# A change to a kernel

A Trainium2 kernel in Tile for eight cores. Each change is traced through the code before it is run; then its result is given, and at the end why.

## The reference

~~~python
import numpy as np
import jax
import jax.numpy as jnp
def _softmax(x, axis=-1):
    return jax.nn.softmax(x, axis=axis)
def _gelu(x):
    return jax.nn.gelu(x, approximate=True)
def _silu(x):
    return jax.nn.silu(x)
def _sigmoid(x):
    return jax.nn.sigmoid(x)
def _layernorm(x, axis=-1, eps=1e-05):
    m = jnp.mean(x, axis=axis, keepdims=True)
    v = jnp.var(x, axis=axis, keepdims=True)
    return (x - m) / jnp.sqrt(v + eps)
def _scatter_add(tgt, idx, src, axis=0):
    return tgt.at[idx].add(src)
def _segment_sum(src, seg, n):
    return jax.ops.segment_sum(src, seg, n)
kernel_name = 'mk_xattn_ffn_d1_seqx_r4_cef4a8'
def setup_float32(seed: int=0):
    np.random.seed(seed)
    _w = jnp.asarray
    def _rec_inputs():
        import jax
        import jax.numpy as jnp
        _rk = jax.random.key(0)
        x = 7.22e-05 + 1 * jax.random.normal(jax.random.fold_in(_rk, 1), (16, 256, 512), jnp.float32)
        _lenS = 256 - jax.random.randint(jax.random.fold_in(_rk, 7), (16,), 0, max(1, 256 // 4) + 1, jnp.int32)
        _lenS2 = 256 - jax.random.randint(jax.random.fold_in(_rk, 8), (16,), 0, max(1, 256 // 4) + 1, jnp.int32)
        _ctx_2048P = jax.random.normal(jax.random.fold_in(_rk, 11), (16, 16, 512), jnp.float32)
        _ctx_2048c = jax.random.dirichlet(jax.random.fold_in(_rk, 511), 0.3 * jnp.ones((16,), jnp.float32), (16, 256))
        _ctx_2048t = jnp.einsum('bsk,bkd->bsd', _ctx_2048c, _ctx_2048P)
        _ctx_2048t = _ctx_2048t * jax.lax.rsqrt(jnp.mean(jnp.square(_ctx_2048t)) + 1e-12) * 0.953939
        ctx_2048 = 4.13588e-05 + 0.999923 * (_ctx_2048t + 0.3 * jax.random.normal(jax.random.fold_in(_rk, 611), (16, 256, 512), jnp.float32))
        return (x, ctx_2048)
    x, ctx_2048 = _rec_inputs()
    def _L0_xattn_setup():
        import jax, jax.numpy as jnp
        import numpy as np
        N_HEADS = 16
        K_CH = 256 // N_HEADS
        SCALE = 1.0 / np.sqrt(K_CH)
        key = jax.random.key(0)
        ks = jax.random.split(key, 10)
        B, C, T = (4, 256, 512)
        Cout = 256
        xavier = lambda k, o, i: jax.random.uniform(k, (o, i), jnp.float32, -1.0, 1.0) * np.sqrt(6.0 / (o + i))
        return {'x': jax.random.normal(ks[0], (B, C, T), jnp.float32), 'c': jax.random.normal(ks[1], (B, C, T), jnp.float32), 'Wq': xavier(ks[2], C, C), 'bq': jnp.zeros((C,), jnp.float32), 'Wk': xavier(ks[3], C, C), 'bk': jnp.zeros((C,), jnp.float32), 'Wv': xavier(ks[4], C, C), 'bv': jnp.zeros((C,), jnp.float32), 'Wo': xavier(ks[5], Cout, C), 'bo': jnp.zeros((Cout,), jnp.float32)}
    _L0_xattn_all = _L0_xattn_setup()
    _L0_xattn_in = {k: v for k, v in _L0_xattn_all.items() if k in ('Wq', 'bq', 'Wk', 'bk', 'Wv', 'bv', 'Wo', 'bo')}
    del _L0_xattn_all
    def _L0_ffn_setup():
        import jax, jax.numpy as jnp
        import numpy as np
        RANK = 64
        SCALING = 1.0 / RANK
        TEMPERATURE = 1.0
        key = jax.random.key(0)
        k_x, k_a, k_b, k_w = jax.random.split(key, 4)
        B_, S, D = (4, 512, 512)
        E, R, O = (8, RANK, 512)
        x = jax.random.normal(k_x, (B_, S, D), dtype=jnp.float32)
        A = jax.random.normal(k_a, (E, R, D), dtype=jnp.float32) * (1.0 / np.sqrt(D))
        Bw = jax.random.normal(k_b, (E, O, R), dtype=jnp.float32) * 0.02
        Wr = jax.random.normal(k_w, (E, D), dtype=jnp.float32) * (1.0 / np.sqrt(D))
        br = jnp.zeros((E,), dtype=jnp.float32)
        return {'x': x, 'A': A, 'B': Bw, 'Wr': Wr, 'br': br}
    _L0_ffn_all = _L0_ffn_setup()
    _L0_ffn_in = {k: v for k, v in _L0_ffn_all.items() if k in ('A', 'B', 'Wr', 'br')}
    del _L0_ffn_all
    return {'x': x, 'ctx_2048': ctx_2048, 'L0_xattn_Wq': _L0_xattn_in['Wq'], 'L0_xattn_bq': _L0_xattn_in['bq'], 'L0_xattn_Wk': _L0_xattn_in['Wk'], 'L0_xattn_bk': _L0_xattn_in['bk'], 'L0_xattn_Wv': _L0_xattn_in['Wv'], 'L0_xattn_bv': _L0_xattn_in['bv'], 'L0_xattn_Wo': _L0_xattn_in['Wo'], 'L0_xattn_bo': _L0_xattn_in['bo'], 'L0_ffn_A': _L0_ffn_in['A'], 'L0_ffn_B': _L0_ffn_in['B'], 'L0_ffn_Wr': _L0_ffn_in['Wr'], 'L0_ffn_br': _L0_ffn_in['br']}
def reference_float32(x, ctx_2048, L0_xattn_Wq, L0_xattn_bq, L0_xattn_Wk, L0_xattn_bk, L0_xattn_Wv, L0_xattn_bv, L0_xattn_Wo, L0_xattn_bo, L0_ffn_A, L0_ffn_B, L0_ffn_Wr, L0_ffn_br):
    import jax
    import jax.numpy as jnp
    def _L0_xattn_ref(x, c, Wq, bq, Wk, bk, Wv, bv, Wo, bo):
        import jax, jax.numpy as jnp
        import numpy as np
        N_HEADS = 16
        K_CH = 256 // N_HEADS
        SCALE = 1.0 / np.sqrt(K_CH)
        B, C, T = x.shape
        H, K = (N_HEADS, K_CH)
        q = jnp.einsum('oc,bct->bot', Wq, x) + bq[None, :, None]
        k = jnp.einsum('oc,bct->bot', Wk, c) + bk[None, :, None]
        v = jnp.einsum('oc,bct->bot', Wv, c) + bv[None, :, None]
        q = q.reshape(B, H, K, T)
        k = k.reshape(B, H, K, -1)
        v = v.reshape(B, H, K, -1)
        scores = jnp.einsum('bhkt,bhks->bhts', q, k) * SCALE
        p = jax.nn.softmax(scores, axis=-1)
        out = jnp.einsum('bhts,bhks->bhkt', p, v)
        out = out.reshape(B, H * K, T)
        return jnp.einsum('oc,bct->bot', Wo, out) + bo[None, :, None]
    def _L0_ffn_ref(x, A, B, Wr, br):
        import jax, jax.numpy as jnp
        import numpy as np
        RANK = 64
        SCALING = 1.0 / RANK
        TEMPERATURE = 1.0
        batch, seq, d = x.shape
        E, out_dim = (B.shape[0], B.shape[1])
        x_flat = x.reshape(-1, d)
        logits = (x_flat @ Wr.T + br) / TEMPERATURE
        probs = jax.nn.softmax(logits, axis=-1)
        expert_idx = jnp.argmax(probs, axis=-1)
        expert_weight = jnp.max(probs, axis=-1)
        h = jnp.einsum('nd,erd->ner', x_flat, A)
        y = jnp.einsum('ner,eor->neo', h, B) * SCALING
        sel = jnp.take_along_axis(y, expert_idx[:, None, None], axis=1)[:, 0, :]
        out_flat = sel * expert_weight[:, None]
        return out_flat.reshape(batch, seq, out_dim)
    x = x + _L0_xattn_ref(_layernorm(x, axis=-1), ctx_2048, L0_xattn_Wq, L0_xattn_bq, L0_xattn_Wk, L0_xattn_bk, L0_xattn_Wv, L0_xattn_bv, L0_xattn_Wo, L0_xattn_bo)
    x = x + _L0_ffn_ref(_layernorm(x, axis=-1), L0_ffn_A, L0_ffn_B, L0_ffn_Wr, L0_ffn_br)
    return x
_drawn_inputs = setup_float32
def setup_float32(seed=0):
    import zlib
    import numpy as np
    out = dict(_drawn_inputs(seed))
    spreads = {'L0_xattn_bq': (0.0, 0.1),
     'L0_xattn_bk': (0.0, 0.8),
     'L0_xattn_bv': (0.0, 0.1),
     'L0_xattn_bo': (0.0, 0.1),
     'L0_ffn_br': (0.0, 0.8)}
    factors = {'L0_ffn_A': 8.0, 'L0_ffn_B': 8.0, 'L0_ffn_Wr': 8.0}
    for name, (base, spread) in spreads.items():
        noise = np.random.default_rng([zlib.crc32(name.encode()), seed]).standard_normal(out[name].shape)
        drawn = base * np.exp(spread * noise) if base else spread * noise
        out[name] = jnp.asarray(drawn.astype(out[name].dtype))
    for name, factor in factors.items():
        out[name] = (out[name] * factor).astype(out[name].dtype)
    return out
def setup_inputs():
    return {k: jnp.asarray(v).astype(jnp.bfloat16) for k, v in setup_float32(0).items()}
def reference(**inputs):
    out = reference_float32(**{k: v.astype(jnp.float32) for k, v in inputs.items()})
    return jax.tree.map(lambda v: v.astype(jnp.bfloat16), out)
~~~

## The kernel

This version passes the check below.

~~~python
from concourse import bass, masks, mybir
from concourse.libnrt import ArmIdentity
from concourse.kernels.custom_comms.operand import get_peer_info
F32 = mybir.dt.float32
BF16 = mybir.dt.bfloat16
AF = mybir.ActivationFunctionType
ALU = mybir.AluOpType
ET = mybir.EngineType
N_ARMS = 512
def input_shard_spec():
    sh = (("core_a", "core_b", "hbm"), None, None)
    return {"x": sh, "ctx_2048": sh}
def arm_routes():
    ids = [ArmIdentity(k, n=N_ARMS) for k in range(N_ARMS)]
    pa_of = {(a.node_id_4, a.logical): a.pa for a in ids}
    routes = {}
    for a in ids:
        base = a.logical - a.logical % 8
        dst = pa_of[(a.node_id_4, base)]
        peer = get_peer_info(a.pa, dst)
        counts = []
        for r in range(1, 8):
            counts.append(get_peer_info(pa_of[(a.node_id_4, base + r)], dst).peer_dma_mask.bit_count())
        routes[int(a)] = (a.logical % 8, peer, counts)
    return routes
def kernel(tc, ins, outs):
    nc = tc.nc
    x, ctx = ins["x"], ins["ctx_2048"]
    out = outs[0]
    out_v = out[:, :, :].rearrange("(r b) (c p) t -> b c p r t", b=2, p=128)
    routes = arm_routes()
    with (
        tc.sbuf_pool(name="const", bufs=1) as cp,
        tc.sbuf_pool(name="work", bufs=2) as wp,
        tc.sbuf_pool(name="pexp", bufs=6) as pp,
        tc.psum_pool(name="ps", bufs=1) as ps_all,
    ):
        recv = [[cp.tile([128, 8, 512], BF16, name=f"recv{b}{c}") for c in range(2)] for b in range(2)]
        x_sb = [cp.tile([128, 2, 512], BF16, name=f"x{b}") for b in range(2)]
        c_sb = [cp.tile([128, 2, 512], BF16, name=f"c{b}") for b in range(2)]
        w_n = {n: cp.tile([128, 2, 256], BF16, name=f"wn_{n}") for n in "qkvo"}
        a_n = cp.tile([128, 4, 512], BF16, name="a_n")
        b_n = cp.tile([128, 4, 8, 64], BF16, name="b_n")
        wr_n = cp.tile([8, 512], BF16, name="wr_n")
        rows = {n: cp.tile([1, 256], BF16, name=f"row_{n}") for n in "qkvo"}
        row_br = cp.tile([1, 8], BF16, name="row_br")
        def ld(eng, dst, src):
            eng.dma_start(out=dst, in_=src)
        def wsrc(n):
            return ins[f"L0_xattn_W{n}"][:, :].rearrange("(j p) c -> p j c", p=128)
        def csrc(t, b):
            return t[b, :, :].rearrange("(j p) t -> p j t", p=128)
        def row(n):
            return ins[f"L0_xattn_b{n}"][:].rearrange("(a c) -> a c", a=1)
        ld(nc.sync, x_sb[0][:, 0], csrc(x, 0)[:, 0])
        ld(nc.scalar, x_sb[0][:, 1], csrc(x, 0)[:, 1])
        ld(nc.sync, w_n["k"][:], wsrc("k"))
        ld(nc.scalar, w_n["q"][:], wsrc("q"))
        ld(nc.sync, c_sb[0][:], csrc(ctx, 0))
        ld(nc.sync, rows["k"][:], row("k"))
        ld(nc.sync, rows["q"][:], row("q"))
        ld(nc.sync, w_n["v"][:], wsrc("v"))
        ld(nc.sync, c_sb[1][:], csrc(ctx, 1))
        ld(nc.sync, x_sb[1][:], csrc(x, 1))
        ld(nc.sync, w_n["o"][:], wsrc("o"))
        for n in "vo":
            ld(nc.sync, rows[n][:], row(n))
        ld(nc.sync, a_n[:], ins["L0_ffn_A"][:, :, :].rearrange("e r d -> (e r) d").rearrange("(k p) d -> p k d", p=128))
        ld(nc.sync, wr_n[:], ins["L0_ffn_Wr"][:, :])
        ld(nc.sync, row_br[:], ins["L0_ffn_br"][:].rearrange("(a c) -> a c", a=1))
        bsrc = ins["L0_ffn_B"][:, :, :].rearrange("e (k p) r -> k p e r", p=128)
        for k in range(4):
            ld(nc.sync, b_n[:, k], bsrc[k])
        warm = cp.tile([128, 512], BF16, name="warm")
        nc.vector.memset(warm[:], 0.0)
        one_row = cp.tile([1, 128], BF16, name="one_row")
        nc.vector.memset(one_row[:], 1.0)
        neg_half = cp.tile([128, 2], F32, name="neg_half")
        nc.vector.memset(neg_half[:], -0.5)
        ident = cp.tile([128, 128], BF16, name="ident")
        masks.make_identity(nc, ident[:])
        head_mask = cp.tile([128, 8], F32, name="head_mask")
        nc.gpsimd.memset(head_mask[:], 1.0)
        nc.gpsimd.affine_select(out=head_mask[:], in_=head_mask[:], compare_op=ALU.is_ge, fill=0.0,
                                base=0, pattern=[[-16, 8]], channel_multiplier=1)
        nc.gpsimd.affine_select(out=head_mask[:], in_=head_mask[:], compare_op=ALU.is_ge, fill=0.0,
                                base=15, pattern=[[16, 8]], channel_multiplier=-1)
        iota8 = cp.tile([128, 8], F32, name="iota8")
        nc.gpsimd.iota(iota8[:], pattern=[[1, 8]], base=0, channel_multiplier=0, allow_small_or_imprecise_dtypes=True)
        wT = {n: cp.tile([128, 2, 256], BF16, name=f"wT_{n}") for n in "qkvo"}
        aT = cp.tile([128, 4, 512], BF16, name="aT")
        bT = cp.tile([128, 4, 512], BF16, name="bT")
        wrT = cp.tile([128, 4, 8], BF16, name="wrT")
        bias_all = cp.tile([128, 2, 2], F32, name="bias_all")
        bias_qk = {"k": bias_all[:, 0], "q": bias_all[:, 1]}
        bv_col = cp.tile([128, 2], BF16, name="bv_col")
        bo_col = cp.tile([128, 2], F32, name="bo_col")
        br_bc = cp.tile([128, 8], F32, name="br_bc")
        v_sb = [cp.tile([128, 4, 16, 17], BF16, name=f"v{b}") for b in range(2)]
        for b in range(2):
            nc.gpsimd.memset(v_sb[b][:, :, :, 16:17], 1.0)
        kz = [[cp.tile([128, 512], BF16, name=f"kz{b}_{h}") for h in range(16)] for b in range(2)]
        q_sb = [[cp.tile([128, 512], BF16, name=f"q{b}{g}") for g in range(2)] for b in range(2)]
        k_sb = [[cp.tile([128, 512], BF16, name=f"k{b}{g}") for g in range(2)] for b in range(2)]
        xn1 = [cp.tile([128, 2, 512], BF16, name=f"xn{b}") for b in range(2)]
        o_sb = [[cp.tile([128, 512], BF16, name=f"osb{b}{c}") for c in range(2)] for b in range(2)]
        attnT = [[cp.tile([128, 512], BF16, name=f"attnT{b}{g}") for g in range(2)] for b in range(2)]
        def bank(i, shape, dt=F32):
            key = "_".join(str(v) for v in shape)
            return ps_all.tile(shape, dt, name=f"bank{i}_{key}_{'f' if dt == F32 else 'b'}", offset=2048 * i)
        def m_ps(shape, dt=F32):
            return bank(7, shape, dt)
        def o_psum(shape, dt=F32):
            return bank(6, shape, dt)
        def dummy(ps, n):
            for _ in range(n):
                nc.tensor.matmul(ps, warm[:, 0:128], warm[:, 0:ps.shape[1]], start=True, stop=True)
        def prep_w(n, eng, bk=7):
            ps = bank(bk, [128, 2, 256], BF16)
            for cc in range(2):
                for oc in range(2):
                    nc.tensor.transpose(ps[:, cc, oc * 128:(oc + 1) * 128], w_n[n][:, oc, cc * 128:(cc + 1) * 128], ident[:])
            eng(wT[n][:], ps[:])
        def prep_bias(bk):
            ps = bank(bk, [128, 2, 2])
            for i, n in enumerate("kq"):
                for g in range(2):
                    nc.tensor.matmul(ps[:, i, g:g + 1], rows[n][:, g * 128:(g + 1) * 128], one_row[:, 0:1], start=True, stop=True)
            nc.scalar.copy(bias_all[:], ps[:])
        def prep_bo():
            ps = m_ps([128, 2])
            for g in range(2):
                nc.tensor.matmul(ps[:, g:g + 1], rows["v"][:, g * 128:(g + 1) * 128], one_row[:, 0:1], start=True, stop=True)
            nc.vector.tensor_copy(bv_col[:], ps[:])
        def prep_bo2():
            ps = m_ps([128, 2])
            for g in range(2):
                sl = slice(g * 128, (g + 1) * 128)
                nc.tensor.matmul(ps[:, g:g + 1], rows["o"][:, sl], one_row[:, 0:1], start=True, stop=False)
                for cc in range(2):
                    nc.tensor.matmul(ps[:, g:g + 1], wT["o"][:, cc, sl], bv_col[:, cc:cc + 1], start=False, stop=cc == 1)
            nc.vector.tensor_copy(bo_col[:], ps[:])
        def prep_a(dc):
            ps = m_ps([128, 512], BF16)
            for k in range(4):
                nc.tensor.transpose(ps[:, k * 128:(k + 1) * 128], a_n[:, k, dc * 128:(dc + 1) * 128], ident[:])
            nc.vector.tensor_copy(aT[:, dc], ps[:])
        def prep_b(ec):
            ps = m_ps([128, 512], BF16)
            for k in range(4):
                nc.tensor.transpose(ps[:, k * 128:(k + 1) * 128], b_n[:, k, 2 * ec:2 * ec + 2, :].rearrange("p e r -> p (e r)"), ident[:])
            nc.vector.tensor_copy(bT[:, ec], ps[:])
        def prep_wr():
            ps = m_ps([128, 4, 8], BF16)
            for dc in range(4):
                nc.tensor.transpose(ps[:, dc], wr_n[:, dc * 128:(dc + 1) * 128], ident[0:8, 0:8])
            nc.vector.tensor_copy(wrT[:], ps[:])
            ps = m_ps([128, 8])
            nc.tensor.matmul(ps[:], one_row[:], row_br[:], start=True, stop=True)
            nc.vector.tensor_copy(br_bc[:], ps[:])
        def rstd(mv, n):
            r = wp.tile([128, n], F32, name=f"rstd{n}")
            nc.vector.tensor_scalar(r[:], mv[:, :, 1], 1e-5, None, ALU.add)
            nc.gpsimd.tensor_tensor(r[:], r[:], neg_half[:, 0:n], ALU.pow)
            return r
        ln = {}
        def ln1_stats(b):
            st6 = wp.tile([128, 2, 6], F32, name="ln_st2")
            mv = wp.tile([128, 2, 2], F32, name="ln_mv2")
            for j in range(2):
                nc.vector.bn_stats(st6[:, j], x_sb[b][:, j])
            for j in range(2):
                nc.vector.bn_aggr(mv[:, j], st6[:, j])
            ln[b] = (mv, rstd(mv, 2))
        def ln1_apply(b):
            mv, r = ln[b]
            for j in range(2):
                nc.vector.tensor_scalar(xn1[b][:, j], x_sb[b][:, j], mv[:, j, 0:1], r[:, j:j + 1], ALU.subtract, ALU.mult)
        def proj_mm(n, b, g, ps, cc):
            src = c_sb[b] if n == "k" else xn1[b]
            nc.tensor.matmul(ps, wT[n][:, cc, g * 128:(g + 1) * 128], src[:, cc], start=cc == 0, stop=cc == 1)
        def proj_evac(n, b, g, ps):
            dst = (k_sb if n == "k" else q_sb)[b][g]
            nc.vector.tensor_scalar(dst[:], ps, bias_qk[n][:, g:g + 1], None, ALU.add)
        held = {}
        def proj_a(n, b, g):
            held["p"] = m_ps([128, 512])
            proj_mm(n, b, g, held["p"][:], 0)
        def proj_b(n, b, g):
            proj_mm(n, b, g, held["p"][:], 1)
            proj_evac(n, b, g, held["p"][:])
        def mk_kz(b, hs, eng):
            for h in hs:
                eng.tensor_scalar(kz[b][h][:], k_sb[b][h // 8][:], head_mask[:, h % 8:h % 8 + 1], 0.0, ALU.mult, ALU.add)
        def proj_v(b, s, bk=7):
            ps = bank(bk, [128, 256])
            for cc in range(2):
                nc.tensor.matmul(ps[:], c_sb[b][:, cc, s * 128:(s + 1) * 128], wT["v"][:, cc], start=cc == 0, stop=cc == 1)
            nc.vector.tensor_copy(v_sb[b][:, s, :, 0:16], ps[:].rearrange("p (h k) -> p h k", k=16))
        tiles = [(b, h, sp) for b in range(2) for h in range(16) for sp in range(2)]
        st = {}
        def emit_qk(i):
            b, h, sp = tiles[i]
            ps = bank(2 * (i % 3), [128, 2, 512])
            for i2 in range(2):
                s = sp * 2 + i2
                nc.tensor.matmul(ps[:, i2], kz[b][h][:, s * 128:(s + 1) * 128], q_sb[b][h // 8][:], start=True, stop=True)
            return ps
        def emit_exp(ps):
            pt = pp.tile([128, 2, 512], BF16, name="p_exp")
            nc.scalar.activation(pt[:], ps[:], AF.Exp, scale=0.25)
            return pt
        def emit_pv(i, pt):
            b, h, sp = tiles[i]
            j = h % 4
            if j == 0 and sp == 0:
                st["o"] = o_psum([128, 4, 4, 17])
            o_ps = st["o"]
            for i2 in range(2):
                s = sp * 2 + i2
                for t in range(4):
                    nc.tensor.matmul(o_ps[:, t, j], pt[:, i2, t * 128:(t + 1) * 128], v_sb[b][:, s, h],
                                     start=(j == 0 and s == 0 and t == 0), stop=(j == 3 and s == 3 and t == 3),
                                     skip_group_check=True)
            if i == len(tiles) - 3:
                normalise(h // 4, slice(0, 3))
            elif i == len(tiles) - 1:
                normalise(h // 4, slice(3, 4))
            elif j == 3 and sp == 1:
                normalise(h // 4, slice(0, 4))
        def normalise(g, js):
            if g % 2 == 0:
                st["an"] = wp.tile([128, 4, 2, 4, 16], BF16, name="attn_n")
            n = js.stop - js.start
            rd = wp.tile([128, 4, n], F32, name=f"rden{n}")
            nc.vector.reciprocal(rd[:], st["o"][:, :, js, 16])
            nc.vector.tensor_tensor(st["an"][:, :, g % 2, js], st["o"][:, :, js, 0:16],
                                    rd[:].unsqueeze(3).to_broadcast([128, 4, n, 16]), ALU.mult)
        def attn_T(ps, ts):
            an = st["an"]
            for k, t in enumerate(ts):
                nc.tensor.transpose(ps[:, k * 128:(k + 1) * 128], an[:, t].rearrange("p g h k -> p (g h k)"), ident[:])
        def attn_T_job(b, g):
            ps = m_ps([128, 512], BF16)
            attn_T(ps, range(4))
            nc.vector.tensor_copy(attnT[b][g][:], ps[:])
        T = [[dict() for _ in range(2)] for _ in range(2)]
        def wo_mm(b, oc, g, ps, start):
            nc.tensor.matmul(ps, wT["o"][:, g, oc * 128:(oc + 1) * 128], attnT[b][g][:], start=start, stop=g == 1)
        def ln2_stats(d, src):
            st6 = wp.tile([128, 1, 6], F32, name="ln_st1")
            mv = wp.tile([128, 1, 2], F32, name="ln_mv1")
            nc.vector.bn_stats(st6[:, 0], src)
            nc.vector.bn_aggr(mv[:, 0], st6[:, 0])
            d["mv"] = mv
        def xc_T(d, ps, dcs):
            for k, dc in enumerate(dcs):
                nc.tensor.transpose(ps[:, k * 128:(k + 1) * 128], d["xc"][:, dc * 128:(dc + 1) * 128], ident[:])
            if "xT" not in d:
                d["xT"] = wp.tile([128, 512], BF16, name="xT")
        def logits(d, ps):
            logits_mm(d, ps)
            logits_evac(d, ps)
            argmax(d)
        def logits_mm(d, ps):
            for dc in range(4):
                nc.tensor.matmul(ps, d["xT"][:, dc * 128:(dc + 1) * 128], wrT[:, dc], start=dc == 0, stop=dc == 3)
        def logits_evac(d, ps):
            d["lg"] = wp.tile([128, 8], F32, name="lg")
            nc.vector.scalar_tensor_tensor(d["lg"][:], ps, d["r"][:], br_bc[:], ALU.mult, ALU.add)
        def argmax(d):
            lg = d["lg"]
            mx = wp.tile([128, 8], F32, name="mx")
            nc.vector.max(mx[:], lg[:])
            ix = wp.tile([128, 8], mybir.dt.uint32, name="ix")
            nc.vector.max_index(ix[:], mx[:], lg[:])
            d["oh"] = wp.tile([128, 8], F32, name="oh")
            nc.vector.tensor_scalar(d["oh"][:], iota8[:], ix[:, 0:1], None, ALU.is_equal)
            nmx = wp.tile([128, 1], F32, name="nmx")
            nc.vector.tensor_scalar(nmx[:], mx[:, 0:1], -1.0, None, ALU.mult)
            d["nmx"] = nmx
        def weight(d):
            ex = wp.tile([128, 8], F32, name="ex")
            sm = wp.tile([128, 1], F32, name="sm")
            nc.scalar.activation(ex[:], d["lg"][:], AF.Exp, bias=d["nmx"][:], accum_out=sm[:])
            d["sm"] = sm
        def weight2(d):
            w = wp.tile([128, 1], F32, name="wgt")
            nc.vector.reciprocal(w[:], d["sm"][:])
            nc.vector.tensor_scalar(w[:], w[:], d["r"][:], 1.0 / 64.0, ALU.mult, ALU.mult)
            d["w"] = w
        def a_mm(d, ps, dcs):
            for dc in dcs:
                nc.tensor.matmul(ps, d["xT"][:, dc * 128:(dc + 1) * 128], aT[:, dc], start=dc == 0, stop=dc == 3)
        def mask_h(d, psh, es):
            if "hm" not in d:
                d["hm"] = wp.tile([128, 512], BF16, name="hm")
                d["hT"] = wp.tile([128, 512], BF16, name="hT")
            n = es.stop - es.start
            cs = slice(es.start * 64, es.stop * 64)
            nc.vector.tensor_tensor(d["hm"][:, cs].rearrange("p (e r) -> p e r", r=64),
                                    psh[:, cs].rearrange("p (e r) -> p e r", r=64),
                                    d["oh"][:, es].unsqueeze(2).to_broadcast([128, n, 64]), ALU.mult)
        def hm_T(d, ps, ecs):
            for k, ec in enumerate(ecs):
                nc.tensor.transpose(ps[:, k * 128:(k + 1) * 128], d["hm"][:, ec * 128:(ec + 1) * 128], ident[:])
        def y_mm(d, ps, ecs):
            for ec in ecs:
                nc.tensor.matmul(ps, d["hT"][:, ec * 128:(ec + 1) * 128], bT[:, ec], start=ec == 0, stop=ec == 3)
        def final(d, b, oc, ps):
            nc.vector.scalar_tensor_tensor(o_sb[b][oc][:], ps, d["w"][:], d["x2"][:], ALU.mult, ALU.add)
        def t0_wo_a(oc):
            d = T[0][oc]
            d["ps"] = m_ps([128, 512])
            wo_mm(0, oc, 0, d["ps"][:], True)
        def t0_wo_b(oc):
            d = T[0][oc]
            wo_mm(0, oc, 1, d["ps"][:], False)
            d["x2"] = wp.tile([128, 512], F32, name="x2")
            nc.vector.scalar_tensor_tensor(d["x2"][:], d["ps"][:], bo_col[:, oc:oc + 1], x_sb[0][:, oc], ALU.add, ALU.add)
            ln2_stats(d, d["x2"][:])
            d["r"] = rstd(d["mv"], 1)
            d["xc"] = wp.tile([128, 512], BF16, name="xc")
            nc.vector.tensor_scalar(d["xc"][:], d["x2"][:], d["mv"][:, 0, 0:1], None, ALU.subtract)
        def t0_T(oc):
            d = T[0][oc]
            ps = m_ps([128, 512], BF16)
            xc_T(d, ps, range(4))
            nc.vector.tensor_copy(d["xT"][:], ps[:])
        def t0_lg(oc):
            logits(T[0][oc], m_ps([128, 8])[:])
        def t0_a(oc, dc):
            d = T[0][oc]
            if dc == 0:
                d["psh"] = m_ps([128, 512])
            a_mm(d, d["psh"][:], [dc])
            if dc == 3:
                mask_h(d, d["psh"][:], slice(0, 8))
        def t0_hT(oc):
            d = T[0][oc]
            ps = m_ps([128, 512], BF16)
            hm_T(d, ps, range(4))
            nc.vector.tensor_copy(d["hT"][:], ps[:])
        def t0_y(oc, ec):
            d = T[0][oc]
            if ec == 0:
                d["psy"] = m_ps([128, 512])
            y_mm(d, d["psy"][:], [ec])
            if ec == 3:
                weight2(d)
                final(d, 0, oc, d["psy"][:])
        def arms():
            for arm in tc.SwitchCoreId([ET.Pool, ET.SP], n=N_ARMS):
                yield routes[int(arm)]
        def remote(cc, peer, b, c, rank, sem):
            cc.remote_dma(recv[b][c][:, rank], o_sb[b][c][:], remote_sem=sem, pid=peer.peer_pid,
                          routing_id=peer.peer_routing_id, dma_engine_mask=peer.peer_dma_mask)
        GROUPS = [[1, 2], [3, 4], [5, 6], [7]]
        def send_mid(cc, b, c, sem, entry=False):
            rv = recv[b][c]
            for rank, peer, masks_of in arms():
                if rank == 0:
                    if entry:
                        cc.wait_entry_barrier(synchronizes=[rv[:]])
                    nc.sync.dma_start(out=out_v[b, c][:, 0], in_=o_sb[b][c][:])
                    cc.wait_inc(sem, sum(masks_of), acquire=[rv[:]])
                    nc.sync.dma_start(out=out_v[b, c][:, 1:8], in_=rv[:, 1:8])
                else:
                    remote(cc, peer, b, c, rank, sem)
        def send_last(cc, b, sems):
            for rank, peer, masks_of in arms():
                for c in range(2):
                    rv = recv[b][c]
                    if rank == 0:
                        nc.sync.dma_start(out=out_v[b, c][:, 0], in_=o_sb[b][c][:])
                        for i, g in enumerate(GROUPS):
                            sl = slice(g[0], g[-1] + 1)
                            cc.wait_inc(sems[4 * c + i], sum(masks_of[r - 1] for r in g), acquire=[rv[:, sl]])
                            nc.sync.dma_start(out=out_v[b, c][:, sl], in_=rv[:, sl])
                    else:
                        i = [rank in g for g in GROUPS].index(True)
                        remote(cc, peer, b, c, rank, sems[4 * c + i])
        shared = [recv[b][c][:] for b in range(2) for c in range(2)]
        with (
            tc.collective(replica_groups=[list(range(8))], shared_outs=shared, sems=10) as cc,
            tc.manual_schedule(engines={ET.PE, ET.Activation, ET.DVE, ET.Pool, ET.SP}),
        ):
            sems = cc.sems
            dps = o_psum([128, 512])
            dummy(dps[:], 5)
            ln1_stats(0)
            prep_w("k", nc.scalar.copy, 7)
            prep_w("q", nc.scalar.copy, 5)
            dummy(dps[:], 1)
            prep_bias(3)
            kps = bank(4, [128, 512])
            for c2 in range(2):
                proj_mm("k", 0, 0, kps[:], c2)
            ln1_apply(0)
            nc.vector.tensor_scalar(kz[0][0][:], kps[:], bias_qk["k"][:, 0:1], head_mask[:, 0:1], ALU.add, ALU.mult)
            prep_w("v", nc.scalar.copy, 7)
            dummy(dps[:], 1)
            qps = [bank(2, [128, 256]), bank(3, [128, 256])]
            for i in range(2):
                for c2 in range(2):
                    nc.tensor.matmul(qps[i][:], wT["q"][:, c2, 0:128], xn1[0][:, c2, i * 256:(i + 1) * 256], start=c2 == 0, stop=c2 == 1)
            nc.vector.tensor_scalar(q_sb[0][0][:, 0:256], qps[0][:], bias_qk["q"][:, 0:1], None, ALU.add)
            nc.scalar.activation(q_sb[0][0][:, 256:512], qps[1][:], AF.Identity, bias=bias_qk["q"][:, 0:1])
            nc.scalar.activation(k_sb[0][0][:], kps[:], AF.Identity, bias=bias_qk["k"][:, 0:1])
            mk_kz(0, range(1, 8), nc.gpsimd)
            proj_v(0, 0, 5)
            proj_v(0, 1, 4)
            L = lambda f, *a: (lambda: f(*a))
            jobs = {
                1: [L(proj_v, 0, 2)], 2: [L(proj_v, 0, 3)],
                3: [L(proj_a, "k", 0, 1)], 4: [L(proj_b, "k", 0, 1), L(mk_kz, 0, range(8, 16), nc.gpsimd)],
                5: [L(proj_a, "q", 0, 1)], 6: [L(proj_b, "q", 0, 1)],
                7: [L(prep_w, "o", nc.vector.tensor_copy)], 8: [prep_bo], 9: [prep_bo2],
                10: [L(proj_a, "k", 1, 0)], 11: [L(proj_b, "k", 1, 0)],
                12: [L(proj_a, "k", 1, 1), L(ln1_stats, 1)], 13: [L(proj_b, "k", 1, 1), L(mk_kz, 1, range(16), nc.gpsimd)],
                15: [L(ln1_apply, 1)],
                16: [L(prep_a, 0)], 17: [L(prep_a, 1)], 18: [L(attn_T_job, 0, 0)],
                19: [L(proj_a, "q", 1, 0)], 20: [L(proj_b, "q", 1, 0)],
                21: [L(proj_a, "q", 1, 1)], 22: [L(proj_b, "q", 1, 1)],
                23: [L(proj_v, 1, 0)], 24: [L(proj_v, 1, 1)], 25: [L(proj_v, 1, 2)], 26: [L(proj_v, 1, 3)],
                27: [L(prep_a, 2)], 28: [L(prep_a, 3)],
                29: [L(prep_b, 0)], 30: [L(prep_b, 1)], 31: [L(prep_b, 2)], 32: [L(prep_b, 3)], 33: [prep_wr],
                34: [L(attn_T_job, 0, 1)],
                35: [L(t0_wo_a, 0)], 36: [L(t0_wo_b, 0)], 37: [L(t0_wo_a, 1)], 38: [L(t0_wo_b, 1)],
                39: [L(t0_T, 0)], 40: [L(t0_T, 1)], 41: [L(t0_lg, 0)],
                42: [L(t0_a, 0, 0)], 43: [L(t0_a, 0, 1), L(weight, T[0][0])], 44: [L(t0_a, 0, 2)], 45: [L(t0_a, 0, 3)], 46: [L(t0_hT, 0)],
                47: [L(t0_y, 0, 0)], 48: [L(t0_y, 0, 1)], 49: [L(t0_y, 0, 2)], 50: [L(t0_y, 0, 3), L(send_mid, cc, 0, 0, sems[0], True)],
                51: [L(attn_T_job, 1, 0)], 52: [L(t0_lg, 1)],
                53: [L(t0_a, 1, 0)], 54: [L(t0_a, 1, 1), L(weight, T[0][1])], 55: [L(t0_a, 1, 2)], 56: [L(t0_a, 1, 3)], 57: [L(t0_hT, 1)],
                58: [L(t0_y, 1, 0)], 59: [L(t0_y, 1, 1)], 60: [L(t0_y, 1, 2)], 61: [L(t0_y, 1, 3), L(send_mid, cc, 0, 1, sems[1])],
            }
            n = len(tiles)
            pts = {}
            for i in range(n):
                pts[i] = emit_exp(emit_qk(i))
                for job in jobs.pop(i, []):
                    job()
                if i >= 2:
                    emit_pv(i - 2, pts.pop(i - 2))
            assert not jobs, jobs
            D = T[1]
            for oc in range(2):
                D[oc]["ps"] = bank(2 + oc, [128, 512])
                nc.tensor.matmul(D[oc]["ps"][:], ident[:], x_sb[1][:, oc], start=True, stop=False)
                wo_mm(1, oc, 0, D[oc]["ps"][:], False)
            emit_pv(n - 2, pts[n - 2])
            dps = bank(5, [128, 512])
            dummy(dps[:], 2)
            emit_pv(n - 1, pts[n - 1])
            dummy(dps[:], 2)
            ah = [bank(7, [128, 256], BF16), bank(4, [128, 256], BF16)]
            for i in range(2):
                attn_T(ah[i], range(2 * i, 2 * i + 2))
            nc.scalar.copy(attnT[1][1][:, 0:256], ah[0][:])
            nc.vector.tensor_copy(attnT[1][1][:, 256:512], ah[1][:])
            dummy(dps[:], 1)
            for oc in range(2):
                wo_mm(1, oc, 1, D[oc]["ps"][:], False)
            dummy(dps[:], 5)
            for oc in range(2):
                d = D[oc]
                ln2_stats(d, d["ps"][:])
                nm = wp.tile([128, 1], F32, name="nmean")
                nc.vector.tensor_scalar(nm[:], d["mv"][:, 0, 0:1], -1.0, None, ALU.mult)
                d["r"] = rstd(d["mv"], 1)
                d["xc"] = wp.tile([128, 512], BF16, name="xc")
                nc.scalar.activation(d["xc"][:], d["ps"][:], AF.Identity, bias=nm[:])
            for oc in range(2):
                d = D[oc]
                xh = [bank((0, 4)[oc], [128, 256], BF16), bank((1, 7)[oc], [128, 256], BF16)]
                for i in range(2):
                    xc_T(d, xh[i], range(2 * i, 2 * i + 2))
                nc.scalar.copy(d["xT"][:, 0:256], xh[0][:])
                nc.vector.tensor_copy(d["xT"][:, 256:512], xh[1][:])
                if oc == 0:
                    dummy(dps[:], 1)
            for oc in range(2):
                d = D[oc]
                d["x2"] = wp.tile([128, 512], F32, name="x2")
                nc.scalar.activation(d["x2"][:], d["ps"][:], AF.Identity, bias=bo_col[:, oc:oc + 1])
            lps = bank(6, [128, 8])
            logits(D[0], lps[:])
            psh = [bank(5, [128, 512]), bank(0, [128, 512])]
            a_mm(D[0], psh[0][:], range(4))
            lps = bank(6, [128, 8])
            logits_mm(D[1], lps[:])
            weight(D[0])
            mask_h(D[0], psh[0][:], slice(0, 4))
            mask_h(D[0], psh[0][:], slice(4, 8))
            ha = [bank(1, [128, 256], BF16), bank(4, [128, 256], BF16)]
            hm_T(D[0], ha[0], range(0, 2))
            nc.scalar.copy(D[0]["hT"][:, 0:256], ha[0][:])
            a_mm(D[1], psh[1][:], range(0, 2))
            logits_evac(D[1], lps[:])
            hm_T(D[0], ha[1], range(2, 4))
            nc.vector.tensor_copy(D[0]["hT"][:, 256:512], ha[1][:])
            a_mm(D[1], psh[1][:], range(2, 4))
            argmax(D[1])
            weight(D[1])
            psy = [bank(7, [128, 512]), bank(5, [128, 512])]
            y_mm(D[0], psy[0][:], range(4))
            weight2(D[0])
            mask_h(D[1], psh[1][:], slice(0, 4))
            mask_h(D[1], psh[1][:], slice(4, 8))
            final(D[0], 1, 0, psy[0][:])
            ha = [bank(2, [128, 256], BF16), bank(3, [128, 256], BF16)]
            for i in range(2):
                hm_T(D[1], ha[i], range(2 * i, 2 * i + 2))
                nc.scalar.copy(D[1]["hT"][:, 256 * i:256 * i + 256], ha[i][:])
            y_mm(D[1], psy[1][:], range(4))
            weight2(D[1])
            final(D[1], 1, 1, psy[1][:])
            send_last(cc, 1, sems[2:10])
~~~

## The check

Each version is built for the chip and then run in the instruction-level simulator with its race detector on. The run must end, and the outputs must be finite and agree with the reference within bounds. A version can fail by a data race, a semaphore race, a deadlock, NaN or inf, wrong values, a read of memory that it has not written, or a refusal by the build. The simulator fills memory that was never written with NaN and refuses most reads of bytes that still belong to an earlier tile. Tile gives a tile its slot at its first write; tiles of one tag take their slots in the order in which the code first writes them, while other ready work may be reordered; a deadlock over slots is found when the kernel is built. The race detector takes semaphore waits and drains, with what follows from them, as order. Queue order serves between TensorE's matmuls and transposes, except in the row-tile case below; on another engine it does not order a compute instruction's write after an earlier compute instruction's read, whatever the distance. It also counts as data races, when nothing orders them, two engines on one PSUM bank and 32-partition quadrant, reads included; two matmuls from different row tiles of one tiling mode into one bank and quadrant; and two Pool instructions in which different Q7 cores both read or both write the same 16 partitions, the cores being counted from each operand's start partition. A wait on an engine's compute instruction covers its earlier compute instructions. Most reads of SBUF or PSUM bytes last written under another tensor's name are refused, padding included.

## Change 1, to the kernel above

~~~diff
--- before.py
+++ after.py
@@ -155,6 +155,7 @@
             for dc in range(4):
                 nc.tensor.transpose(ps[:, dc], wr_n[:, dc * 128:(dc + 1) * 128], ident[0:8, 0:8])
             nc.vector.tensor_copy(wrT[:], ps[:])
+        def prep_br():
             ps = m_ps([128, 8])
             nc.tensor.matmul(ps[:], one_row[:], row_br[:], start=True, stop=True)
             nc.vector.tensor_copy(br_bc[:], ps[:])
@@ -179,16 +180,14 @@
         def proj_mm(n, b, g, ps, cc):
             src = c_sb[b] if n == "k" else xn1[b]
             nc.tensor.matmul(ps, wT[n][:, cc, g * 128:(g + 1) * 128], src[:, cc], start=cc == 0, stop=cc == 1)
-        def proj_evac(n, b, g, ps):
+        def proj(n, b, g, half):
+            cs = slice(256 * half, 256 * half + 256)
+            src = c_sb[b] if n == "k" else xn1[b]
             dst = (k_sb if n == "k" else q_sb)[b][g]
-            nc.vector.tensor_scalar(dst[:], ps, bias_qk[n][:, g:g + 1], None, ALU.add)
-        held = {}
-        def proj_a(n, b, g):
-            held["p"] = m_ps([128, 512])
-            proj_mm(n, b, g, held["p"][:], 0)
-        def proj_b(n, b, g):
-            proj_mm(n, b, g, held["p"][:], 1)
-            proj_evac(n, b, g, held["p"][:])
+            ps = m_ps([128, 256])
+            for cc in range(2):
+                nc.tensor.matmul(ps[:], wT[n][:, cc, g * 128:(g + 1) * 128], src[:, cc, cs], start=cc == 0, stop=cc == 1)
+            nc.vector.tensor_scalar(dst[:, cs], ps[:], bias_qk[n][:, g:g + 1], None, ALU.add)
         def mk_kz(b, hs, eng):
             for h in hs:
                 eng.tensor_scalar(kz[b][h][:], k_sb[b][h // 8][:], head_mask[:, h % 8:h % 8 + 1], 0.0, ALU.mult, ALU.add)
@@ -232,9 +231,13 @@
             if g % 2 == 0:
                 st["an"] = wp.tile([128, 4, 2, 4, 16], BF16, name="attn_n")
             n = js.stop - js.start
+            src = st["o"]
+            if n == 4:
+                src = wp.tile([128, 4, 4, 17], F32, name="o_raw")
+                nc.vector.tensor_copy(src[:], st["o"][:])
             rd = wp.tile([128, 4, n], F32, name=f"rden{n}")
-            nc.vector.reciprocal(rd[:], st["o"][:, :, js, 16])
-            nc.vector.tensor_tensor(st["an"][:, :, g % 2, js], st["o"][:, :, js, 0:16],
+            nc.vector.reciprocal(rd[:], src[:, :, js, 16])
+            nc.vector.tensor_tensor(st["an"][:, :, g % 2, js], src[:, :, js, 0:16],
                                     rd[:].unsqueeze(3).to_broadcast([128, 4, n, 16]), ALU.mult)
         def attn_T(ps, ts):
             an = st["an"]
@@ -289,39 +292,41 @@
             nc.vector.reciprocal(w[:], d["sm"][:])
             nc.vector.tensor_scalar(w[:], w[:], d["r"][:], 1.0 / 64.0, ALU.mult, ALU.mult)
             d["w"] = w
-        def a_mm(d, ps, dcs):
+        def a_mm(d, ps, half, dcs):
             for dc in dcs:
-                nc.tensor.matmul(ps, d["xT"][:, dc * 128:(dc + 1) * 128], aT[:, dc], start=dc == 0, stop=dc == 3)
-        def mask_h(d, psh, es):
+                nc.tensor.matmul(ps, d["xT"][:, dc * 128:(dc + 1) * 128], aT[:, dc, 256 * half:256 * half + 256],
+                                 start=dc == 0, stop=dc == 3)
+        def mask_h(d, ps, half):
             if "hm" not in d:
                 d["hm"] = wp.tile([128, 512], BF16, name="hm")
                 d["hT"] = wp.tile([128, 512], BF16, name="hT")
-            n = es.stop - es.start
-            cs = slice(es.start * 64, es.stop * 64)
-            nc.vector.tensor_tensor(d["hm"][:, cs].rearrange("p (e r) -> p e r", r=64),
-                                    psh[:, cs].rearrange("p (e r) -> p e r", r=64),
-                                    d["oh"][:, es].unsqueeze(2).to_broadcast([128, n, 64]), ALU.mult)
+            nc.vector.tensor_tensor(d["hm"][:, 256 * half:256 * half + 256].rearrange("p (e r) -> p e r", r=64),
+                                    ps.rearrange("p (e r) -> p e r", r=64),
+                                    d["oh"][:, 4 * half:4 * half + 4].unsqueeze(2).to_broadcast([128, 4, 64]), ALU.mult)
         def hm_T(d, ps, ecs):
             for k, ec in enumerate(ecs):
                 nc.tensor.transpose(ps[:, k * 128:(k + 1) * 128], d["hm"][:, ec * 128:(ec + 1) * 128], ident[:])
-        def y_mm(d, ps, ecs):
+        def y_mm(d, ps, cs, ecs):
             for ec in ecs:
-                nc.tensor.matmul(ps, d["hT"][:, ec * 128:(ec + 1) * 128], bT[:, ec], start=ec == 0, stop=ec == 3)
-        def final(d, b, oc, ps):
-            nc.vector.scalar_tensor_tensor(o_sb[b][oc][:], ps, d["w"][:], d["x2"][:], ALU.mult, ALU.add)
-        def t0_wo_a(oc):
+                nc.tensor.matmul(ps, d["hT"][:, ec * 128:(ec + 1) * 128], bT[:, ec, cs], start=ec == 0, stop=ec == 3)
+        def final(d, b, oc, ps, cs):
+            nc.vector.scalar_tensor_tensor(o_sb[b][oc][:, cs], ps, d["w"][:], d["x2"][:, cs], ALU.mult, ALU.add)
+        HALF = [slice(0, 256), slice(256, 512)]
+        FULL = slice(0, 512)
+        def t0_wo(oc, half):
             d = T[0][oc]
-            d["ps"] = m_ps([128, 512])
-            wo_mm(0, oc, 0, d["ps"][:], True)
-        def t0_wo_b(oc):
-            d = T[0][oc]
-            wo_mm(0, oc, 1, d["ps"][:], False)
-            d["x2"] = wp.tile([128, 512], F32, name="x2")
-            nc.vector.scalar_tensor_tensor(d["x2"][:], d["ps"][:], bo_col[:, oc:oc + 1], x_sb[0][:, oc], ALU.add, ALU.add)
-            ln2_stats(d, d["x2"][:])
-            d["r"] = rstd(d["mv"], 1)
-            d["xc"] = wp.tile([128, 512], BF16, name="xc")
-            nc.vector.tensor_scalar(d["xc"][:], d["x2"][:], d["mv"][:, 0, 0:1], None, ALU.subtract)
+            cs = HALF[half]
+            ps = m_ps([128, 256])
+            for g in range(2):
+                nc.tensor.matmul(ps[:], wT["o"][:, g, oc * 128:(oc + 1) * 128], attnT[0][g][:, cs], start=g == 0, stop=g == 1)
+            if half == 0:
+                d["x2"] = wp.tile([128, 512], F32, name="x2")
+            nc.vector.scalar_tensor_tensor(d["x2"][:, cs], ps[:], bo_col[:, oc:oc + 1], x_sb[0][:, oc, cs], ALU.add, ALU.add)
+            if half == 1:
+                ln2_stats(d, d["x2"][:])
+                d["r"] = rstd(d["mv"], 1)
+                d["xc"] = wp.tile([128, 512], BF16, name="xc")
+                nc.vector.tensor_scalar(d["xc"][:], d["x2"][:], d["mv"][:, 0, 0:1], None, ALU.subtract)
         def t0_T(oc):
             d = T[0][oc]
             ps = m_ps([128, 512], BF16)
@@ -329,26 +334,27 @@
             nc.vector.tensor_copy(d["xT"][:], ps[:])
         def t0_lg(oc):
             logits(T[0][oc], m_ps([128, 8])[:])
-        def t0_a(oc, dc):
+        def t0_a(oc, half, part):
             d = T[0][oc]
-            if dc == 0:
-                d["psh"] = m_ps([128, 512])
-            a_mm(d, d["psh"][:], [dc])
-            if dc == 3:
-                mask_h(d, d["psh"][:], slice(0, 8))
+            if part == 0:
+                d["psh"] = m_ps([128, 256])
+            a_mm(d, d["psh"][:], half, range(2 * part, 2 * part + 2))
+            if part == 1:
+                mask_h(d, d["psh"][:], half)
         def t0_hT(oc):
             d = T[0][oc]
             ps = m_ps([128, 512], BF16)
             hm_T(d, ps, range(4))
             nc.vector.tensor_copy(d["hT"][:], ps[:])
-        def t0_y(oc, ec):
+        def t0_y(oc, half, part):
             d = T[0][oc]
-            if ec == 0:
-                d["psy"] = m_ps([128, 512])
-            y_mm(d, d["psy"][:], [ec])
-            if ec == 3:
-                weight2(d)
-                final(d, 0, oc, d["psy"][:])
+            if part == 0:
+                d["psy"] = m_ps([128, 256])
+            y_mm(d, d["psy"][:], HALF[half], range(2 * part, 2 * part + 2))
+            if part == 1:
+                if half == 0:
+                    weight2(d)
+                final(d, 0, oc, d["psy"][:], HALF[half])
         def arms():
             for arm in tc.SwitchCoreId([ET.Pool, ET.SP], n=N_ARMS):
                 yield routes[int(arm)]
@@ -409,39 +415,39 @@
             nc.scalar.activation(k_sb[0][0][:], kps[:], AF.Identity, bias=bias_qk["k"][:, 0:1])
             mk_kz(0, range(1, 8), nc.gpsimd)
             proj_v(0, 0, 5)
-            proj_v(0, 1, 4)
+            proj_v(0, 1, 6)
             L = lambda f, *a: (lambda: f(*a))
             jobs = {
                 1: [L(proj_v, 0, 2)], 2: [L(proj_v, 0, 3)],
-                3: [L(proj_a, "k", 0, 1)], 4: [L(proj_b, "k", 0, 1), L(mk_kz, 0, range(8, 16), nc.gpsimd)],
-                5: [L(proj_a, "q", 0, 1)], 6: [L(proj_b, "q", 0, 1)],
+                3: [L(proj, "k", 0, 1, 0)], 4: [L(proj, "k", 0, 1, 1), L(mk_kz, 0, range(8, 16), nc.gpsimd)],
+                5: [L(proj, "q", 0, 1, 0)], 6: [L(proj, "q", 0, 1, 1)],
                 7: [L(prep_w, "o", nc.vector.tensor_copy)], 8: [prep_bo], 9: [prep_bo2],
-                10: [L(proj_a, "k", 1, 0)], 11: [L(proj_b, "k", 1, 0)],
-                12: [L(proj_a, "k", 1, 1), L(ln1_stats, 1)], 13: [L(proj_b, "k", 1, 1), L(mk_kz, 1, range(16), nc.gpsimd)],
-                15: [L(ln1_apply, 1)],
-                16: [L(prep_a, 0)], 17: [L(prep_a, 1)], 18: [L(attn_T_job, 0, 0)],
-                19: [L(proj_a, "q", 1, 0)], 20: [L(proj_b, "q", 1, 0)],
-                21: [L(proj_a, "q", 1, 1)], 22: [L(proj_b, "q", 1, 1)],
-                23: [L(proj_v, 1, 0)], 24: [L(proj_v, 1, 1)], 25: [L(proj_v, 1, 2)], 26: [L(proj_v, 1, 3)],
-                27: [L(prep_a, 2)], 28: [L(prep_a, 3)],
-                29: [L(prep_b, 0)], 30: [L(prep_b, 1)], 31: [L(prep_b, 2)], 32: [L(prep_b, 3)], 33: [prep_wr],
-                34: [L(attn_T_job, 0, 1)],
-                35: [L(t0_wo_a, 0)], 36: [L(t0_wo_b, 0)], 37: [L(t0_wo_a, 1)], 38: [L(t0_wo_b, 1)],
-                39: [L(t0_T, 0)], 40: [L(t0_T, 1)], 41: [L(t0_lg, 0)],
-                42: [L(t0_a, 0, 0)], 43: [L(t0_a, 0, 1), L(weight, T[0][0])], 44: [L(t0_a, 0, 2)], 45: [L(t0_a, 0, 3)], 46: [L(t0_hT, 0)],
-                47: [L(t0_y, 0, 0)], 48: [L(t0_y, 0, 1)], 49: [L(t0_y, 0, 2)], 50: [L(t0_y, 0, 3), L(send_mid, cc, 0, 0, sems[0], True)],
-                51: [L(attn_T_job, 1, 0)], 52: [L(t0_lg, 1)],
-                53: [L(t0_a, 1, 0)], 54: [L(t0_a, 1, 1), L(weight, T[0][1])], 55: [L(t0_a, 1, 2)], 56: [L(t0_a, 1, 3)], 57: [L(t0_hT, 1)],
-                58: [L(t0_y, 1, 0)], 59: [L(t0_y, 1, 1)], 60: [L(t0_y, 1, 2)], 61: [L(t0_y, 1, 3), L(send_mid, cc, 0, 1, sems[1])],
+                10: [L(proj, "k", 1, 0, 0), L(ln1_stats, 1)], 11: [L(proj, "k", 1, 0, 1)],
+                12: [L(proj, "k", 1, 1, 0)], 13: [L(proj, "k", 1, 1, 1), L(mk_kz, 1, range(16), nc.gpsimd)],
+                14: [prep_wr], 15: [prep_br, L(ln1_apply, 1)],
+                16: [L(prep_a, 0)], 17: [L(prep_a, 1)], 18: [L(prep_a, 2)], 19: [L(attn_T_job, 0, 0)],
+                20: [L(proj, "q", 1, 0, 0)], 21: [L(proj, "q", 1, 0, 1)],
+                22: [L(proj, "q", 1, 1, 0)], 23: [L(proj, "q", 1, 1, 1)],
+                24: [L(proj_v, 1, 0)], 25: [L(proj_v, 1, 1)], 26: [L(proj_v, 1, 2)], 27: [L(proj_v, 1, 3)],
+                28: [L(prep_a, 3)], 29: [L(prep_b, 0)], 30: [L(prep_b, 1)], 32: [L(prep_b, 2)], 34: [L(prep_b, 3)],
+                35: [L(attn_T_job, 0, 1)],
+                36: [L(t0_wo, 0, 0)], 37: [L(t0_wo, 0, 1)], 38: [L(t0_wo, 1, 0)], 39: [L(t0_wo, 1, 1)],
+                40: [L(t0_T, 0)], 41: [L(t0_lg, 0)], 42: [L(t0_T, 1)],
+                43: [L(t0_a, 0, 0, 0)], 44: [L(t0_a, 0, 0, 1), L(weight, T[0][0])], 45: [L(t0_a, 0, 1, 0)], 46: [L(t0_a, 0, 1, 1)],
+                47: [L(t0_lg, 1)], 48: [L(t0_hT, 0)],
+                49: [L(t0_y, 0, 0, 0)], 50: [L(t0_y, 0, 0, 1)], 51: [L(t0_y, 0, 1, 0)], 52: [L(t0_y, 0, 1, 1), L(send_mid, cc, 0, 0, sems[0], True)],
+                53: [L(t0_a, 1, 0, 0)], 54: [L(t0_a, 1, 0, 1), L(weight, T[0][1])], 55: [L(t0_a, 1, 1, 0)], 56: [L(t0_a, 1, 1, 1)],
+                57: [L(attn_T_job, 1, 0)], 58: [L(t0_hT, 1)],
+                59: [L(t0_y, 1, 0, 0)], 60: [L(t0_y, 1, 0, 1)], 61: [L(t0_y, 1, 1, 0)], 62: [L(t0_y, 1, 1, 1), L(send_mid, cc, 0, 1, sems[1])],
             }
             n = len(tiles)
             pts = {}
             for i in range(n):
                 pts[i] = emit_exp(emit_qk(i))
+                if i >= 2:
+                    emit_pv(i - 2, pts.pop(i - 2))
                 for job in jobs.pop(i, []):
                     job()
-                if i >= 2:
-                    emit_pv(i - 2, pts.pop(i - 2))
             assert not jobs, jobs
             D = T[1]
             for oc in range(2):
@@ -449,10 +455,9 @@
                 nc.tensor.matmul(D[oc]["ps"][:], ident[:], x_sb[1][:, oc], start=True, stop=False)
                 wo_mm(1, oc, 0, D[oc]["ps"][:], False)
             emit_pv(n - 2, pts[n - 2])
+            emit_pv(n - 1, pts[n - 1])
             dps = bank(5, [128, 512])
-            dummy(dps[:], 2)
-            emit_pv(n - 1, pts[n - 1])
-            dummy(dps[:], 2)
+            dummy(dps[:], 1)
             ah = [bank(7, [128, 256], BF16), bank(4, [128, 256], BF16)]
             for i in range(2):
                 attn_T(ah[i], range(2 * i, 2 * i + 2))
@@ -461,7 +466,7 @@
             dummy(dps[:], 1)
             for oc in range(2):
                 wo_mm(1, oc, 1, D[oc]["ps"][:], False)
-            dummy(dps[:], 5)
+            dummy(dps[:], 4)
             for oc in range(2):
                 d = D[oc]
                 ln2_stats(d, d["ps"][:])
@@ -470,49 +475,48 @@
                 d["r"] = rstd(d["mv"], 1)
                 d["xc"] = wp.tile([128, 512], BF16, name="xc")
                 nc.scalar.activation(d["xc"][:], d["ps"][:], AF.Identity, bias=nm[:])
-            for oc in range(2):
-                d = D[oc]
-                xh = [bank((0, 4)[oc], [128, 256], BF16), bank((1, 7)[oc], [128, 256], BF16)]
-                for i in range(2):
-                    xc_T(d, xh[i], range(2 * i, 2 * i + 2))
-                nc.scalar.copy(d["xT"][:, 0:256], xh[0][:])
-                nc.vector.tensor_copy(d["xT"][:, 256:512], xh[1][:])
-                if oc == 0:
-                    dummy(dps[:], 1)
-            for oc in range(2):
+            def x2_evac(oc):
                 d = D[oc]
                 d["x2"] = wp.tile([128, 512], F32, name="x2")
                 nc.scalar.activation(d["x2"][:], d["ps"][:], AF.Identity, bias=bo_col[:, oc:oc + 1])
+            xh = [[bank(0, [128, 256], BF16), bank(1, [128, 256], BF16)], [bank(4, [128, 256], BF16), bank(7, [128, 256], BF16)]]
+            x2_evac(0)
+            for oc in range(2):
+                for i in range(2):
+                    xc_T(D[oc], xh[oc][i], range(2 * i, 2 * i + 2))
+                    (nc.vector.tensor_copy, nc.scalar.copy)[oc](D[oc]["xT"][:, HALF[i]], xh[oc][i][:])
+                if oc == 0:
+                    dummy(dps[:], 1)
             lps = bank(6, [128, 8])
             logits(D[0], lps[:])
-            psh = [bank(5, [128, 512]), bank(0, [128, 512])]
-            a_mm(D[0], psh[0][:], range(4))
+            weight(D[0])
+            psh = [[bank(5, [128, 256]), bank(0, [128, 256])], [bank(4, [128, 256]), bank(7, [128, 256])]]
+            ha = [[bank(1, [128, 256], BF16), bank(2, [128, 256], BF16)], None]
+            for i in range(2):
+                a_mm(D[0], psh[0][i][:], i, range(4))
+                mask_h(D[0], psh[0][i][:], i)
             lps = bank(6, [128, 8])
             logits_mm(D[1], lps[:])
-            weight(D[0])
-            mask_h(D[0], psh[0][:], slice(0, 4))
-            mask_h(D[0], psh[0][:], slice(4, 8))
-            ha = [bank(1, [128, 256], BF16), bank(4, [128, 256], BF16)]
-            hm_T(D[0], ha[0], range(0, 2))
-            nc.scalar.copy(D[0]["hT"][:, 0:256], ha[0][:])
-            a_mm(D[1], psh[1][:], range(0, 2))
+            a_mm(D[1], psh[1][0][:], 0, range(4))
             logits_evac(D[1], lps[:])
-            hm_T(D[0], ha[1], range(2, 4))
-            nc.vector.tensor_copy(D[0]["hT"][:, 256:512], ha[1][:])
-            a_mm(D[1], psh[1][:], range(2, 4))
+            for i in range(2):
+                hm_T(D[0], ha[0][i], range(2 * i, 2 * i + 2))
+                (nc.scalar.copy, nc.vector.tensor_copy)[i](D[0]["hT"][:, HALF[i]], ha[0][i][:])
+            a_mm(D[1], psh[1][1][:], 1, range(4))
+            x2_evac(1)
             argmax(D[1])
             weight(D[1])
-            psy = [bank(7, [128, 512]), bank(5, [128, 512])]
-            y_mm(D[0], psy[0][:], range(4))
+            psy = [bank(6, [128, 512]), bank(5, [128, 512])]
+            y_mm(D[0], psy[0][:], FULL, range(4))
+            mask_h(D[1], psh[1][0][:], 0)
             weight2(D[0])
-            mask_h(D[1], psh[1][:], slice(0, 4))
-            mask_h(D[1], psh[1][:], slice(4, 8))
-            final(D[0], 1, 0, psy[0][:])
-            ha = [bank(2, [128, 256], BF16), bank(3, [128, 256], BF16)]
+            mask_h(D[1], psh[1][1][:], 1)
+            final(D[0], 1, 0, psy[0][:], FULL)
+            ha[1] = [bank(0, [128, 256], BF16), bank(3, [128, 256], BF16)]
             for i in range(2):
-                hm_T(D[1], ha[i], range(2 * i, 2 * i + 2))
-                nc.scalar.copy(D[1]["hT"][:, 256 * i:256 * i + 256], ha[i][:])
-            y_mm(D[1], psy[1][:], range(4))
+                hm_T(D[1], ha[1][i], range(2 * i, 2 * i + 2))
+                nc.scalar.copy(D[1]["hT"][:, HALF[i]], ha[1][i][:])
+            y_mm(D[1], psy[1][:], FULL, range(4))
             weight2(D[1])
-            final(D[1], 1, 1, psy[1][:])
+            final(D[1], 1, 1, psy[1][:], FULL)
             send_last(cc, 1, sems[2:10])
~~~

### Trace

1. The diff in order.
 - `prep_wr` is split; `prep_br` is a separate job on bank 7.
 - `proj_a`/`proj_b` become `proj(n, b, g, half)`: `m_ps([128, 256])`, columns 256·half of `k_sb`/`q_sb`.
 - `normalise` gains tag `o_raw`, [128,4,4,17] F32, when `n == 4`.
 - `a_mm`, `mask_h`, `y_mm`, `final`, `t0_wo`, `t0_a` and `t0_y` work by column halves.
 - `proj_v(0, 1, ...)` moves from bank 4 to bank 6.
 - The job table is renumbered: `attn_T_job` at 19, 35, 57 (was 18, 34, 51).
 - In the main loop `emit_pv(i - 2, ...)` now runs before the jobs of trip i.
 - The tail has fewer dummies, `x2_evac`, and new banks for `psh`, `ha`, `psy`.

2. `proj`. Trip 3 writes columns 0:256 of `k_sb[0][1]`, trip 4 columns 256:512, then `mk_kz(0, range(8, 16))` reads the whole tile. Tile 16 (h = 8) is the first to use those, at trip 16. For q, trips 5 and 6 fill `q_sb[0][1]`, also before 16. For batch 1, `k` is written at 10 to 13, `kz` at 13, `ln1_stats` at 10, `ln1_apply` at 15, `q` at 20 to 23, `proj_v` at 24 to 27; tile 32 comes at trip 32. All bytes have a writer first. `proj_mm` survives for the prologue.

3. Bank 6 for `proj_v(0, 1, 6)`. The bank held `dps` of `o_psum([128, 512])`, whose last dummy precedes. `o_psum([128, 4, 4, 17])` is first written by `emit_pv(0)` at trip 2, after the copy out of `proj_v` is written. The uses follow one another, and a slot changes hands only after its accessors.

4. `o_raw`. `nc.vector.tensor_copy(src[:], st["o"][:])` has one PSUM input and an SBUF output, legal for VectorE. With `n == 4`, j runs 0..3, so all four heads have been accumulated, 4·4·17 = 272 columns. For tiles 61 and 63 n is 3 and 1 and PSUM is read directly, as before. Two slots add 2176 bytes to a pool far from its limit.

5. Does moving `emit_pv` ahead of the jobs alter which tile `st["an"]` names when a job reads it? `attn_T` takes `an = st["an"]` at the call. `normalise` replaces it: `if g % 2 == 0: st["an"] = wp.tile(...)`. Tile index is 32b + 2h + sp, and trip i emits PV for i − 2.
 - b = 0, g = 0: h = 3, sp = 1, index 7, trip 9: new tile, slot 0. g = 1: index 15, trip 17.
 - g = 2: index 23, trip 25: new tile, slot 1. g = 3: index 31, trip 33.
 - b = 1, g = 0: index 39, trip 41: new tile, slot 0. g = 1: index 47, trip 49.
 - b = 1, g = 2: index 55, trip 57: new tile, slot 1. g = 3 is normalised by indices 61 and 63.

6. Now the three reads. `attn_T_job(0, 0)` at trip 19 lies between 17 and 25: right tile, both halves written. `attn_T_job(0, 1)` at trip 35 lies between 33 and 41: right. `attn_T_job(1, 0)` at trip 57 coincides with the replacement. The order in the trip is now

   `emit_pv(i - 2, pts.pop(i - 2))`
   `for job in jobs.pop(i, []): job()`

   so `emit_pv(55)` runs first. There b = 1, h = 11, sp = 1, j = 3. Index 55 is neither `len(tiles) - 3` = 61 nor 63, so the branch `elif j == 3 and sp == 1` calls `normalise(2, slice(0, 4))`. g is even, so `st["an"]` becomes a fresh tile, and only `[:, :, 0, 0:4]` is written.

7. What the job then reads: `an[:, t].rearrange("p g h k -> p (g h k)")`, 128 columns covering g index 0 and 1. Index 1, columns 64..127 of each t, is first written by `normalise(3, slice(0, 3))` after `emit_pv(61)` at trip 63. So at trip 57 the transposes read half of the new tile before anything has written it under that name. Slot 1 was held by the b = 0, g = 2..3 tile; those bytes belong to that earlier tile. Could a dependency make the transpose await the later write? The read is traced before that write, so the later write waits for the read instead. No cycle arises. The batch-1 tile with heads 0..7 is never transposed.

8. Would a build deadlock come earlier? Among the remaining `wp` tags in two slots: `x2` is first written at 36 and 38 and freed by `final` at 52 and 62; `xc` at 37 and 39, read at 40 and 42; `rstd1` at 37 and 39, read last by `weight2` at 50 and 60; `lg` and `oh` at 41 and 47, read by 46 and 56; `xT` at 40 and 42, read by 46 and 56. Tail tiles come after these. In bank 7, `psh` pairs 43–44, 45–46, 53–54, 55–56 and `psy` pairs 49–50, 51–52, 59–60, 61–62 have no other bank 7 job between their halves. No cycle.

9. Tail banks. `xh` uses 0, 1, 4, 7; `psh[0]` uses 5, 0 after the last `dps` dummy and the `xh[0][0]` copy. `ha[0]` uses 1 and 2; bank 2 is freed by `x2_evac(0)`, written earlier. `psh[1]` uses 4 and 7 after the `xh[1]` copies. `psy[0]` in bank 6 follows `logits_evac(D[1], lps[:])`; `psy[1]` in bank 5 follows `mask_h(D[0], ..., 0)`. `ha[1]` in bank 3 follows `x2_evac(1)`, and in bank 0 follows `mask_h(D[0], ..., 1)`. Each old tile's last reader is written before its successor, so the waits point backwards.

10. `send_mid` moves to 52 and 62, each after the second `final` half of its `o_sb`. Semaphore counts and indices are unchanged.

11. Weighing. One fault stands: at trip 57 `attn_T_job(1, 0)` reads a fresh `attn_n` tile whose second group is unwritten and whose bytes belong to an earlier tile. It is fixed by program order, hence certain on every schedule. Were that read allowed, wrong values would follow, but the refused read comes first. The forecast is a failure on a read of memory that still holds another tile's data.

Verdict before the run: it reads memory that it has not written, or goes out of bounds (chance of passing: 3 in 100).

### Result

The version gave wrong values.

~~~text
AssertionError: relative error 2.186377e-01 > 2e-2
assert 0.2186377160970689 < 0.02
~~~

## Trying a fix

Steps 6 and 7 name the fault: at trip 57 `attn_T_job(1, 0)` transposes the wrong `attn_n` tile. The check refused no read; the wrong `attnT[1][0]` reached the outputs, giving relative error 2.186377e-01 against the bound 2e-2. The job must run within trips 49 to 56.

~~~diff
--- before.py
+++ after.py
@@ -437,6 +437,6 @@
                 47: [L(t0_lg, 1)], 48: [L(t0_hT, 0)],
                 49: [L(t0_y, 0, 0, 0)], 50: [L(t0_y, 0, 0, 1)], 51: [L(t0_y, 0, 1, 0)], 52: [L(t0_y, 0, 1, 1), L(send_mid, cc, 0, 0, sems[0], True)],
-                53: [L(t0_a, 1, 0, 0)], 54: [L(t0_a, 1, 0, 1), L(weight, T[0][1])], 55: [L(t0_a, 1, 1, 0)], 56: [L(t0_a, 1, 1, 1)],
-                57: [L(attn_T_job, 1, 0)], 58: [L(t0_hT, 1)],
+                53: [L(attn_T_job, 1, 0)], 54: [L(t0_a, 1, 0, 0)], 55: [L(t0_a, 1, 0, 1), L(weight, T[0][1])], 56: [L(t0_a, 1, 1, 0)],
+                57: [L(t0_a, 1, 1, 1)], 58: [L(t0_hT, 1)],
                 59: [L(t0_y, 1, 0, 0)], 60: [L(t0_y, 1, 0, 1)], 61: [L(t0_y, 1, 1, 0)], 62: [L(t0_y, 1, 1, 1), L(send_mid, cc, 0, 1, sems[1])],
             }
~~~

At trip 53 `st["an"]` is still the tile filled at trips 41 and 49, and its replacement comes at 57. Bank 7 is between users: `psy` closes at 52 and the next `psh` opens at 54. The halves of `t0_a` stay adjacent, and the last mask at 57 precedes `t0_hT` at 58. No space or semaphore count changes. The remaining risk is a second value fault that this one hid, which the walk over the jobs and the tail does not show. Chance of passing: 93 in 100.

The patched version passed the check.

The run confirms that moving the job cures the fault: the transposes take batch 1's heads 0..7. Nothing of the change is given up except the spare trip between the last `mask_h` of `T[0][1]` and `t0_hT(1)`. Trip 56, after `t0_a(1, 1, 1)` had closed bank 7, would have served as well. Why the simulator refused no read stays unproven, and the patched version was not run on a chip.

## Why change 1 failed

The rule comes from the code: a job transposes whatever `st["an"]` names when it is called. Step 6 has the rebinding right; what the job then takes had two parts. Group 0 of `attnT[1][0]` got heads 8..11 in place of 0..3, all of them written. Group 1 was unwritten in the new tile, and likely still held batch 0's heads 12..15, left by the tile that had the slot. All of these values are finite, so the run could end and fail on its values.

The first kernel was protected by the job's place at 51, between the second write of the right tile and the rebinding, where the order of the jobs and `emit_pv` makes no difference. Its own order, jobs first, would have read the right tile even at 57. The wrong heads follow from program order, so a chip would compute wrong values too (not run).

The trace in hindsight. Steps 5 to 7 found the right line and trip. The error is in step 11, "the refused read comes first". It was assumed without checking that the transposes' read is among the reads that the simulator refuses. The check refuses most reads of "bytes last written under another tensor's name", not all. The result shows that no refusal came; the reason is not shown.

Step 7 noted that the tile with heads 0..7 "is never transposed" but gave it second rank, although wrong values were assured wherever the read was let through. The patched version passed, so no further fault was found in the job table or the tail.

To carry over. When jobs and the step that rebinds a shared handle such as `st["an"]` swap order, or when either moves to another trip, list for each job the trips between which the handle names its tile. As the check refuses most reads of a stale slot, not all, weigh wrong finite values as well as a refused read.
